# A change to a kernel

A Trainium2 kernel in Tile for eight cores. Each change is traced through the code before it is run; then its result is given, and at the end why.

## The inputs

From the reference program:

~~~python
kernel_name = 'mk_vit_tower_d1_tok_img1024_r4_e7ac50'
~~~

The reference program's inputs, by name, type and shape, before any split over the cores:

~~~text
x: bfloat16 [4, 1, 1024, 256]
L0_tok_W1: bfloat16 [256, 128]
L0_tok_b1: bfloat16 [128]
L0_tok_W2: bfloat16 [128, 1]
L0_tok_b2: bfloat16 [1]
L0_attn_ln1_g: bfloat16 [256]
L0_attn_ln1_b: bfloat16 [256]
L0_attn_ln2_g: bfloat16 [256]
L0_attn_ln2_b: bfloat16 [256]
L0_attn_att_mix_k: bfloat16 [1, 1, 256]
L0_attn_att_mix_v: bfloat16 [1, 1, 256]
L0_attn_att_mix_r: bfloat16 [1, 1, 256]
L0_attn_time_decay: bfloat16 [256]
L0_attn_time_first: bfloat16 [256]
L0_attn_Wk: bfloat16 [256, 256]
L0_attn_Wv: bfloat16 [256, 256]
L0_attn_Wr: bfloat16 [256, 256]
L0_attn_Wo: bfloat16 [256, 256]
L0_attn_ffn_mix_k: bfloat16 [1, 1, 256]
L0_attn_ffn_mix_r: bfloat16 [1, 1, 256]
L0_attn_Wk_ffn: bfloat16 [1024, 256]
L0_attn_Wr_ffn: bfloat16 [256, 256]
L0_attn_Wv_ffn: bfloat16 [256, 1024]
L0_ffn_Wg: bfloat16 [256, 1]
L0_ffn_Wq: bfloat16 [256, 256]
L0_ffn_Wk: bfloat16 [256, 256]
L0_ffn_Wv: bfloat16 [256, 256]
L0_ffn_Wo: bfloat16 [256, 256]
~~~

## The kernel

This version passes the check below.

~~~python
from contextlib import ExitStack
import numpy as np
import concourse.bass as bass
from concourse import mybir
from concourse.replica_groups import get_cc_xor_peer_info
F32 = mybir.dt.float32
F32R = mybir.dt.float32r
BF = mybir.dt.bfloat16
F16 = mybir.dt.float16
I32 = mybir.dt.int32
ALU = mybir.AluOpType
ACT = mybir.ActivationFunctionType
AX = mybir.AxisListType
ALL = [list(range(8))]
EPS = 1e-5
NEG = -1e38
TIE = 1e-30
def input_shard_spec():
    return {"x": (("core_a", "core_b"), None, None, None)}
def _core_consts():
    c = np.zeros((8, 128, 16), np.float32)
    for r in range(8):
        half = r & 1
        c[r, :, 0] = half
        c[r, :, 1] = 0.0 if half else NEG
        c[r, :, 2] = 0.0 if half else TIE
        c[r, :, 3] = TIE if half else 0.0
        if half:
            c[r, :, 4 + r - 1] = 1.0
        c[r, :, 12] = 256.0 * half
        c[r, :, 13] = -256.0 * half
        c[r, 16::32, 14] = 16.0
    return c
def kernel(tc, ins, outs):
    nc = tc.nc
    v, s, g, pe = nc.vector, nc.scalar, nc.gpsimd, nc.tensor
    x = ins["x"]
    out = outs[0].rearrange("b t c -> (b t) c")
    W = {k: a for k, a in ins.items()}
    tri = np.triu(np.ones((128, 128), np.float32), 1) * TIE
    ident = np.eye(128, dtype=np.float32)
    ramp = np.tile((511 - np.arange(512, dtype=np.float32))[None], (128, 1))
    iota = np.tile(np.arange(512, dtype=np.float32)[None], (128, 1))
    slotid = np.zeros((128, 4), np.float32)
    for st in range(4):
        slotid[:, st] = st * 128 + np.arange(128)
    sc_np = np.concatenate([ident, tri, ramp, iota, slotid], 1)
    sconst_d = nc.inline_tensor(sc_np, name="sconst")
    cconst_d = nc.inline_tensor(_core_consts(), name="cconst")
    pid = nc.sync.partition_id()
    half = pid & 1 if hasattr(pid, "__and__") else pid % 2
    with (
        tc.sbuf_pool(name="sb", bufs=1) as sb,
        tc.sbuf_pool(name="wk", bufs=2) as wk,
        ExitStack() as tc_stack,
    ):
        SHARE = {"z": "z", "z2": "z", "tok": "z", "xn": "xn", "xn2": "xn", "d1": "d", "d2": "d", "kr": "kr", "th2": "kr",
                 "ks": "ks", "base": "ks",
                 "C": "C", "big": "C", "vs": "vs", "lb": "vs", "th": "th", "Lr": "th", "X": "X", "PT": "X"}
        LATE = {"C", "big", "P", "kT", "qT", "selT", "rrow", "fin0", "fin1", "fin2", "fin3", "mqp", "mkp", "rcv16", "Vt"}
        for a_, b_ in (("xk", "xk2"), ("xr", "xr2")):
            for e_ in "hl":
                SHARE[a_ + e_] = SHARE[b_ + e_] = a_ + e_
        def T(shape, dt=F32, name=None):
            return (wb if name in LATE else sb).tile(shape, dt, name=name, tag=SHARE.get(name, name))
        def R(shape, dt, tag, bufs=2):
            return (wa if tag in SCAN else wk).tile(shape, dt, tag=tag, name=tag, bufs=bufs)
        SCAN = {"amin", "amax", "e2b", "e2", "AB", "D"}
        early = ExitStack()
        ps1 = ExitStack()
        pp_ = ps1.enter_context(tc.psum_pool(name="ps", bufs=8))
        wa = early.enter_context(tc.sbuf_pool(name="wa", bufs=1))
        def PS(shape=(128, 512), dt=F32):
            return pp_.tile(list(shape), dt, tag="ps", name="ps")
        xt = T([128, 4, 256], BF, "xt")
        nc.sync.dma_start(out=xt[:], in_=x[0, 0, bass.ds(half * 512, 512), :].rearrange("(t p) c -> p t c", p=128))
        xh = T([1, 256], BF, "xh")
        nc.sync.dma_start(out=xh[:], in_=x[0, 0, bass.ds(half * 511, 1), :])
        cc_ = T([128, 16], F32, "cc")
        nc.sync.dma_start(out=cc_[:], in_=cconst_d[bass.ds(pid, 1), :, :].rearrange("o p c -> (o p) c"))
        sc_ = T([128, 128 + 128 + 512 + 512 + 4], F32, "sc")
        nc.scalar.dma_start(out=sc_[:], in_=sconst_d[:, :])
        idf = sc_[:, 0:128]
        tri_ = sc_[:, 128:256]
        ramp_ = sc_[:, 256:768]
        iota_ = sc_[:, 768:1280]
        slotid_ = sc_[:, 1280:1284]
        vrow = T([22, 128], BF, "vrow")
        names = ["ln1_g", "ln1_b", "att_mix_k", "att_mix_v", "att_mix_r", "time_decay", "time_first",
                 "ln2_g", "ln2_b", "ffn_mix_k", "ffn_mix_r"]
        for i, n in enumerate(names):
            a = W["L0_attn_" + n]
            a = a[:] if len(a.shape) == 1 else a[0, 0, :]
            nc.scalar.dma_start(out=vrow[2 * i:2 * i + 2, :], in_=a.rearrange("(t p) -> t p", p=128))
        def load_w(name, rows, cols, eng):
            t = T([128, rows // 128, cols], BF, "w_" + name)
            eng.dma_start(out=t[:], in_=W[name].rearrange("(t p) c -> p t c", p=128))
            return t
        wk_n = load_w("L0_attn_Wk", 256, 256, nc.sync)
        wv_n = load_w("L0_attn_Wv", 256, 256, nc.sync)
        wr_n = load_w("L0_attn_Wr", 256, 256, nc.sync)
        wo_n = load_w("L0_attn_Wo", 256, 256, nc.sync)
        wkf_n = load_w("L0_attn_Wk_ffn", 1024, 256, nc.sync)
        wrf_n = load_w("L0_attn_Wr_ffn", 256, 256, nc.sync)
        wvf_n = load_w("L0_attn_Wv_ffn", 256, 1024, nc.sync)
        mq_n = load_w("L0_ffn_Wq", 256, 256, nc.sync)
        mk_n = load_w("L0_ffn_Wk", 256, 256, nc.sync)
        mv_n = load_w("L0_ffn_Wv", 256, 256, nc.sync)
        mo_n = load_w("L0_ffn_Wo", 256, 256, nc.sync)
        wg_row = T([1, 256], BF, "wg_row")
        nc.sync.dma_start(out=wg_row[:], in_=W["L0_ffn_Wg"].rearrange("c o -> o c"))
        half_m = cc_[:, 0:1]
        neg_m = cc_[:, 1:2]
        sel8 = cc_[:, 4:12]
        idb = T([128, 128], BF, "idb")
        v.tensor_copy(idb[:], idf)
        ones_b = T([128, 128], BF, "ones_b")
        g.memset(ones_b[:], 1.0)
        ones_f = T([128, 128], F32, "ones_f")
        g.memset(ones_f[:], 1.0)
        vp = PS((128, 22), BF)
        pe.transpose(vp[:], vrow[:], idb[0:22, 0:22])
        V = T([128, 22], F32, "V")
        v.tensor_copy(V[:], vp[:])
        def vec(n):
            i = names.index(n)
            return V[:, 2 * i:2 * i + 2]
        omm = T([128, 5, 2], F32, "omm")
        for i, n in enumerate(["att_mix_k", "att_mix_v", "att_mix_r", "ffn_mix_k", "ffn_mix_r"]):
            v.tensor_scalar(omm[:, i, :], vec(n), -1.0, 1.0, ALU.mult, ALU.add)
        negw = T([128, 2], F32, "negw")
        s.activation(negw[:], vec("time_decay"), ACT.Exp)
        w_ = T([128, 2], F32, "w_")
        v.tensor_scalar(w_[:], negw[:], -1.0, None, ALU.mult)
        u_ = vec("time_first")
        gm = T([128, 2], F32, "gm")
        v.tensor_scalar(gm[:], vec("ln1_g"), half_m, None, ALU.mult)
        bm = T([128, 2], F32, "bm")
        v.tensor_scalar(bm[:], vec("ln1_b"), half_m, None, ALU.mult)
        def transpose_w(nat, ot, it, name):
            t = T([128, it, ot * 128], BF, name)
            blocks = [(i, o) for i in range(it) for o in range(ot)]
            for b0 in range(0, len(blocks), 8):
                blk = blocks[b0:b0 + 8]
                p = PS((128, len(blk) * 128), BF)
                for k, (i, o) in enumerate(blk):
                    pe.transpose(p[:, k * 128:(k + 1) * 128], nat[:, o, i * 128:(i + 1) * 128], idb[:])
                flat = t[:].rearrange("p i o -> p (i o)")
                nc.any.tensor_copy(flat[:, b0 * 128:(b0 + len(blk)) * 128], p[:])
            return t
        wkT = transpose_w(wk_n, 2, 2, "wkT")
        wvT = transpose_w(wv_n, 2, 2, "wvT")
        wrT = transpose_w(wr_n, 2, 2, "wrT")
        def rsqrt(o, i):
            n = o.shape[-1]
            a = R([128, n], F32, f"rq_a{n}")
            y0 = R([128, n], I32, f"rq_i{n}")
            t1 = R([128, n], F32, f"rq_t{n}")
            v.tensor_scalar(a[:], i, EPS, None, ALU.add)
            v.tensor_scalar(y0[:], a[:].bitcast(I32), -0.5, 1597463007.0, ALU.mult, ALU.add)
            y = y0[:].bitcast(F32)
            for it in range(3):
                v.tensor_tensor(t1[:], y, y, ALU.mult)
                v.scalar_tensor_tensor(t1[:], t1[:], -0.5, a[:], ALU.mult, ALU.mult)
                v.scalar_tensor_tensor(o if it == 2 else y, t1[:], 1.5, y, ALU.add, ALU.mult)
        def stats(src, n, mv, st):
            for t in range(n):
                v.bn_stats(st[:, t, :], src(t))
                v.bn_aggr(mv[:, t, :], st[:, t, :])
        mv1 = T([128, 5, 2], F32, "mv1")
        g.memset(mv1[:], 1.0)
        st1 = T([128, 5, 6], F32, "st1")
        stats(lambda t: xt[:, t, :], 4, mv1, st1)
        v.bn_stats(st1[0:1, 4, :], xh[:])
        v.bn_aggr(mv1[0:1, 4, :], st1[0:1, 4, :])
        rs1 = T([128, 5], F32, "rs1")
        rsqrt(rs1[:], mv1[:, :, 1])
        t5 = T([128, 5], F32, "t5")
        v.tensor_tensor(t5[:], rs1[:], rs1[:], ALU.mult)
        v.tensor_tensor(t5[:], t5[:], mv1[:, :, 1], ALU.mult)
        rz = T([128, 5], F32, "rz")
        rsqrt(rz[:], t5[:])
        v.tensor_tensor(rz[:], rz[:], rs1[:], ALU.mult)
        z = T([128, 4, 256], F32, "z")
        for t in range(4):
            v.tensor_scalar(z[:, t, :], xt[:, t, :], mv1[:, t, 0:1], rz[:, t:t + 1], ALU.subtract, ALU.mult)
        zh = T([1, 256], F32, "zh")
        v.tensor_scalar(zh[:], xh[:], mv1[0:1, 4, 0:1], rz[0:1, 4:5], ALU.subtract, ALU.mult)
        X = T([128, 4, 256], F32, "X")
        for t in range(4):
            g.tensor_scalar(X[:, t, :], xt[:, t, :], mv1[:, t, 0:1], rs1[:, t:t + 1], ALU.subtract, ALU.mult)
        def to_channels(src, dst, gv, bv):
            for ct in range(2):
                p = PS()
                for t in range(4):
                    pe.transpose(p[:, t * 128:(t + 1) * 128], src[:, t, ct * 128:(ct + 1) * 128], idf)
                s.activation(dst[:, ct, 1:513], p[:], ACT.Identity, bias=bv[:, ct:ct + 1], scale=gv[:, ct:ct + 1])
        xn = T([128, 2, 513], F32, "xn")
        to_channels(z, xn, vec("ln1_g"), vec("ln1_b"))
        for ct in range(2):
            p = PS((128, 1))
            pe.transpose(p[:], zh[:, ct * 128:(ct + 1) * 128], idf[0:1, 0:1])
            s.activation(xn[:, ct, 0:1], p[:], ACT.Identity, bias=bm[:, ct:ct + 1], scale=gm[:, ct:ct + 1])
        def diff(xn_, name):
            d = T([128, 2, 512], F32, name)
            for ct in range(2):
                g.tensor_tensor(d[:, ct, :], xn_[:, ct, 0:512], xn_[:, ct, 1:513], ALU.subtract)
            return d
        def mix(xn_, d, i, name):
            hi = T([128, 2, 512], BF, name + "h")
            lo = T([128, 2, 512], BF, name + "l")
            for ct in range(2):
                xm = R([128, 512], F32, "xm", 4)
                v.scalar_tensor_tensor(xm[:], d[:, ct, :], omm[:, i, ct:ct + 1], xn_[:, ct, 1:513], ALU.mult, ALU.add)
                s.copy(hi[:, ct, :], xm[:])
                g.tensor_tensor(lo[:, ct, :], xm[:], hi[:, ct, :], ALU.subtract)
            return hi, lo
        def proj(hl, wT, m):
            p = PS()
            n = 0
            for ct in range(2):
                for a in hl:
                    pe.matmul(p[:], lhsT=wT[:, ct, m * 128:(m + 1) * 128], rhs=a[:, ct, :], start=n == 0, stop=n == 3)
                    n += 1
            return p
        d1 = diff(xn, "d1")
        xk = mix(xn, d1, 0, "xk")
        xv = mix(xn, d1, 1, "xv")
        xr = mix(xn, d1, 2, "xr")
        kp = [proj(xk, wkT, m) for m in range(2)]
        ks = T([128, 2, 512], F32, "ks")
        for ct in range(2):
            s.copy(ks[:, ct, :], kp[ct][:])
        pend = T([128, 2], F32, "pend")
        kr = T([128, 2, 512], F32, "kr")
        for ct in range(2):
            v.scalar_tensor_tensor(kr[:, ct, :], ramp_, w_[:, ct:ct + 1], ks[:, ct, :], ALU.mult, ALU.add)
            v.reduce_max(pend[:, ct:ct + 1], kr[:, ct, :], axis=AX.X)
        pall = T([128, 8, 2], F32, "pall")
        with tc.collective(replica_groups=ALL, shared_outs=[pall[:]], sems=1) as cc:
            inc = cc.remote_dma_broadcast_einops(pall[:], pend[:], remote_sem=cc.sems[0], repeat="R p f -> S p R f")
            cc.wait_inc(cc.sems[0], inc, acquire=[pall[:]])
        vs = T([128, 2, 512], F32, "vs")
        for ct in range(2):
            p = proj(xv, wvT, ct)
            s.copy(vs[:, ct, :], p[:])
        npend = T([128, 2], F32, "npend")
        v.tensor_scalar(npend[:], pend[:], -1.0, None, ALU.mult)
        ab = T([128, 2, 2], F32, "ab")
        for ct in range(2):
            ek = R([128, 512], F32, "ek")
            s.activation(ek[:], kr[:, ct, :], ACT.Exp, bias=npend[:, ct:ct + 1], accum_out=ab[:, 1, ct:ct + 1])
            ek2 = R([128, 512], F32, "ek2")
            v.scalar_tensor_tensor(ek2[:], ek[:], 1.0, vs[:, ct, :], ALU.mult, ALU.mult, accum_out=ab[:, 0, ct:ct + 1])
        aball = T([128, 8, 4], F32, "aball")
        with tc.collective(replica_groups=ALL, shared_outs=[aball[:]], sems=1) as cc:
            inc = cc.remote_dma_broadcast_einops(aball[:], ab[:].rearrange("p a b -> p (a b)"), remote_sem=cc.sems[0], repeat="R p f -> S p R f")
            cc.wait_inc(cc.sems[0], inc, acquire=[aball[:]])
        th = T([128, 2, 512], F32, "th")
        for ct in range(2):
            p = proj(xr, wrT, ct)
            s.activation(th[:, ct, :], p[:], ACT.Tanh, scale=0.5)
        def select_prev(allt, n, name):
            tmp = T([128, n, 8], F32, name + "t")
            v.tensor_tensor(tmp[:], allt[:].rearrange("p r c -> p c r"), sel8.unsqueeze(1).to_broadcast([128, n, 8]), ALU.mult)
            o = T([128, n], F32, name)
            v.reduce_sum(o[:], tmp[:], axis=AX.X)
            return o
        p0 = select_prev(pall, 2, "p0")
        PPt = T([128, 2, 513], F32, "PPt")
        v.tensor_scalar(PPt[:, :, 0], p0[:], neg_m, None, ALU.add)
        ab0 = select_prev(aball, 4, "ab0")
        rwh = T([128, 2, 512], BF, "rwh")
        rwl = T([128, 2, 512], BF, "rwl")
        for ct in range(2):
            v.tensor_tensor_scan(PPt[:, ct, 1:513], w_[:, ct:ct + 1].to_broadcast([128, 512]), ks[:, ct, :],
                                 PPt[:, ct, 0:1], ALU.add, ALU.max)
            D = R([128, 512], F32, "D")
            v.tensor_tensor(D[:], ks[:, ct, :], PPt[:, ct, 0:512], ALU.subtract)
            amin = R([128, 2, 512], F32, "amin")
            amax = R([128, 2, 512], F32, "amax")
            v.tensor_scalar(amin[:, 0, :], D[:], negw[:, ct:ct + 1], 0.0, ALU.add, ALU.min)
            v.tensor_scalar(amax[:, 0, :], D[:], negw[:, ct:ct + 1], 0.0, ALU.add, ALU.max)
            v.tensor_scalar(amin[:, 1, :], D[:], u_[:, ct:ct + 1], 0.0, ALU.add, ALU.min)
            v.tensor_scalar(amax[:, 1, :], D[:], u_[:, ct:ct + 1], 0.0, ALU.add, ALU.max)
            e1 = amax
            s.activation(e1[:], amax[:], ACT.Exp, scale=-1.0)
            e2b = R([128, 2, 512], F32, "e2b")
            s.activation(e2b[:, 1, :], amin[:, 0, :], ACT.Exp)
            e2 = R([128, 2, 512], F32, "e2")
            s.activation(e2[:, 1, :], amin[:, 1, :], ACT.Exp)
            g.tensor_tensor(e2b[:, 0, :], e2b[:, 1, :], vs[:, ct, :], ALU.mult)
            g.tensor_tensor(e2[:, 0, :], e2[:, 1, :], vs[:, ct, :], ALU.mult)
            AB = R([128, 2, 513], F32, "AB")
            for a in (1, 0):
                v.tensor_copy(AB[:, a, 0:1], ab0[:, 2 * a + ct:2 * a + ct + 1])
                v.tensor_tensor_scan(AB[:, a, 1:513], e1[:, 0, :], e2b[:, a, :], ab0[:, 2 * a + ct:2 * a + ct + 1],
                                     ALU.mult, ALU.add)
            nd = amin
            v.tensor_tensor(nd[:], AB[:, :, 0:512], e1[:, 1, :].unsqueeze(1).to_broadcast([128, 2, 512]), ALU.mult)
            v.tensor_tensor(nd[:], nd[:], e2[:], ALU.add)
            q = R([128, 512], F32, "ek")
            v.reciprocal(q[:], nd[:, 1, :])
            v.tensor_tensor(q[:], q[:], nd[:, 0, :], ALU.mult)
            rw = R([128, 512], F32, "ek2")
            v.scalar_tensor_tensor(rw[:], th[:, ct, :], 1.0, q[:], ALU.add, ALU.mult)
            s.copy(rwh[:, ct, :], rw[:])
            v.tensor_tensor(rwl[:, ct, :], rw[:], rwh[:, ct, :], ALU.subtract)
        early.close()
        wb = tc_stack.enter_context(tc.sbuf_pool(name="wb", bufs=1, reuse_waits="tile"))
        woT = transpose_w(wo_n, 2, 2, "woT")
        wkfT = transpose_w(wkf_n, 8, 2, "wkfT")
        wrfT = transpose_w(wrf_n, 2, 2, "wrfT")
        wvfT = transpose_w(wvf_n, 2, 8, "wvfT")
        x1 = T([128, 4, 256], F32, "x1")
        mv2 = T([128, 4, 2], F32, "mv2")
        st2 = T([128, 4, 6], F32, "st2")
        z2 = T([128, 4, 256], F32, "z2")
        rs2 = T([128, 4], F32, "rs2")
        def tok_proj(hl, wT, t):
            p = PS((128, 256))
            n = 0
            for ct in range(2):
                for a in hl:
                    pe.matmul(p[:], lhsT=a[:, ct, t * 128:(t + 1) * 128], rhs=wT[:, ct, :], start=n == 0, stop=n == 3)
                    n += 1
            return p
        def ln_tile(src, t, mv, st, rs, dst):
            v.bn_stats(st[:, t, :], src[:, t, :])
            v.bn_aggr(mv[:, t, :], st[:, t, :])
            rsqrt(rs[:, t:t + 1], mv[:, t, 1:2])
            v.tensor_scalar(dst[:, t, :], src[:, t, :], mv[:, t, 0:1], rs[:, t:t + 1], ALU.subtract, ALU.mult)
        for t in range(4):
            p = tok_proj((rwh, rwl), woT, t)
            v.scalar_tensor_tensor(x1[:, t, :], p[:], 0.5, X[:, t, :], ALU.mult, ALU.add)
            ln_tile(x1, t, mv2, st2, rs2, z2)
        xn2 = T([128, 2, 513], F32, "xn2")
        to_channels(z2, xn2, vec("ln2_g"), vec("ln2_b"))
        lastc = T([128, 2], F32, "lastc")
        v.tensor_copy(lastc[:], xn2[:, :, 512])
        lall = T([128, 8, 2], F32, "lall")
        with tc.collective(replica_groups=ALL, shared_outs=[lall[:]], sems=1) as cc:
            inc = cc.remote_dma_broadcast_einops(lall[:], lastc[:], remote_sem=cc.sems[0], repeat="R p f -> S p R f")
            cc.wait_inc(cc.sems[0], inc, acquire=[lall[:]])
        l0 = select_prev(lall, 2, "l0")
        v.tensor_copy(xn2[:, :, 0], l0[:])
        base = T([128, 4, 256], F32, "base")
        for t in range(4):
            g.tensor_tensor(base[:, t, :], x1[:, t, :], xt[:, t, :], ALU.add)
        d2 = diff(xn2, "d2")
        xk2 = mix(xn2, d2, 3, "xk2")
        xr2 = mix(xn2, d2, 4, "xr2")
        kfh = T([128, 8, 512], BF, "kfh")
        kfl = T([128, 8, 512], BF, "kfl")
        for f in range(8):
            p = proj(xk2, wkfT, f)
            r = R([128, 512], F32, "ek")
            s.activation(r[:], p[:], ACT.Relu)
            kf = R([128, 512], F32, "ek2")
            v.tensor_tensor(kf[:], r[:], r[:], ALU.mult)
            s.copy(kfh[:, f, :], kf[:])
            v.tensor_tensor(kfl[:, f, :], kf[:], kfh[:, f, :], ALU.subtract)
        th2 = T([128, 4, 256], F32, "th2")
        for t in range(4):
            p = tok_proj(xr2, wrfT, t)
            s.activation(th2[:, t, :], p[:], ACT.Tanh, scale=0.5)
        h2 = T([128, 4, 256], F32, "h2")
        mv3 = T([128, 4, 2], F32, "mv3")
        st3 = T([128, 4, 6], F32, "st3")
        rs3 = T([128, 4], F32, "rs3")
        tok = T([128, 4, 256], F32, "tok")
        tok16 = T([128, 8, 256], F16, "tok16")
        lg = T([128, 8], F32, "lg")
        wgb = T([128, 256], F32, "wgb")
        pw = PS((128, 256))
        pe.matmul(pw[:], lhsT=ones_b[0:1, :], rhs=wg_row[:], start=True, stop=True)
        s.copy(wgb[:], pw[:])
        for t in range(4):
            p = PS((128, 256))
            n = 0
            for f in range(8):
                for a in (kfh, kfl):
                    pe.matmul(p[:], lhsT=a[:, f, t * 128:(t + 1) * 128], rhs=wvfT[:, f, :], start=n == 0, stop=n == 15)
                    n += 1
            sk = R([128, 256], F32, "sk")
            v.scalar_tensor_tensor(sk[:], th2[:, t, :], 1.0, p[:], ALU.add, ALU.mult)
            v.scalar_tensor_tensor(h2[:, t, :], sk[:], 0.5, base[:, t, :], ALU.mult, ALU.add)
            ln_tile(h2, t, mv3, st3, rs3, tok)
            s.copy(tok16[:, t, :], tok[:, t, :])
            tw = R([128, 256], F32, "tw")
            v.scalar_tensor_tensor(tw[:], tok[:, t, :], 1.0, wgb[:], ALU.mult, ALU.mult, accum_out=lg[:, t:t + 1])
        snd16 = T([128, 4, 256], F16, "rcv16")
        rlg = T([128, 4], F32, "rlg")
        lgo = T([128, 4], F32, "lgo")
        v.tensor_copy(lgo[:], lg[:, 0:4])
        def pair_exchange(items, stream):
            with tc.collective(replica_groups=ALL, shared_outs=[d for d, _ in items], sems=len(items), stream=stream,
                               alternate_barrier_sems=True) as cc:
                for arm in tc.SwitchCoreId([mybir.EngineType.Pool], n=128):
                    peer = get_cc_xor_peer_info(arm.logical, 1, node_id_4=arm.node_id_4)
                    for i, (d, a) in enumerate(items):
                        cc.remote_dma(d, a, remote_sem=cc.sems[i], pid=peer.peer_pid, routing_id=peer.peer_routing_id,
                                      dma_engine_mask=peer.peer_dma_mask)
                for i, (d, a) in enumerate(items):
                    cc.wait_inc(cc.sems[i], 16, acquire=[d])
        pair_exchange([(rlg[:], lgo[:]), (snd16[:], tok16[:, 0:4, :])], "pair")
        v.tensor_copy(lg[:, 4:8], rlg[:])
        def tk(t):
            return tok16[:, t, :] if t < 4 else snd16[:, t - 4, :]
        lb = T([128, 8, 128], F32, "lb")
        for hf in range(2):
            v.tensor_copy(lb[:, 4 * hf:4 * hf + 4, :], lg[:, 4 * hf:4 * hf + 4].unsqueeze(2).to_broadcast([128, 4, 128]))
        Lr = T([128, 1024], F32, "Lr")
        for hf in range(2):
            p = PS()
            for t in range(4):
                pe.transpose(p[:, t * 128:(t + 1) * 128], lb[:, 4 * hf + t, :], idf)
            s.copy(Lr[:, hf * 512:(hf + 1) * 512], p[:])
        C = T([128, 8, 1024], BF, "C")
        for j in range(8):
            hf, jt = j // 4, j % 4
            lj = lg[:, j:j + 1]
            oth = slice(512, 1024) if hf == 0 else slice(0, 512)
            v.tensor_scalar(C[:, j, oth], Lr[:, oth], lj, cc_[:, 2 + hf:3 + hf], ALU.subtract, ALU.is_lt)
            b = hf * 512
            if jt > 0:
                v.tensor_scalar(C[:, j, b:b + jt * 128], Lr[:, b:b + jt * 128], lj, 0.0, ALU.subtract, ALU.is_lt)
            if jt < 3:
                v.tensor_scalar(C[:, j, b + jt * 128 + 128:b + 512], Lr[:, b + jt * 128 + 128:b + 512], lj, TIE,
                                ALU.subtract, ALU.is_lt)
            dsl = slice(b + jt * 128, b + jt * 128 + 128)
            v.scalar_tensor_tensor(C[:, j, dsl], Lr[:, dsl], lj, tri_, ALU.subtract, ALU.is_lt)
        rkp = PS((128, 8))
        for i in range(8):
            for j in range(8):
                pe.matmul(rkp[:, i:i + 1], lhsT=C[:, j, i * 128:(i + 1) * 128], rhs=ones_b[:, 0:1], start=j == 0, stop=j == 7)
        rk = T([128, 8], F32, "rk")
        v.tensor_copy(rk[:], rkp[:])
        rrp = PS()
        for j in range(8):
            pe.matmul(rrp[:], lhsT=ones_b[:], rhs=C[:, j, 0:512], start=j == 0, stop=j == 7)
        rrow = T([128, 512], F32, "rrow")
        s.copy(rrow[:], rrp[:])
        io16 = T([128, 512], F16, "io16")
        v.tensor_scalar(io16[:, 0:256], iota_[:, 0:256], cc_[:, 12:13], None, ALU.add)
        v.tensor_scalar(io16[:, 256:512], iota_[:, 256:512], cc_[:, 13:14], None, ALU.add)
        slid = T([128, 4], F32, "slid")
        v.tensor_scalar(slid[:, 0:2], slotid_[:, 0:2], cc_[:, 12:13], None, ALU.add)
        v.tensor_scalar(slid[:, 2:4], slotid_[:, 2:4], cc_[:, 13:14], None, ALU.add)
        P = T([128, 8, 512], F16, "P")
        for t in range(8):
            v.tensor_scalar(P[:, t, :], io16[:], rk[:, t:t + 1], None, ALU.is_equal)
        PT = T([128, 4, 512], BF, "PT")
        for st in range(4):
            v.tensor_scalar(PT[:, st, :], rrow[:], slid[:, st:st + 1], None, ALU.is_equal)
        selT = T([128, 2, 512], F16, "selT")
        for ct in range(2):
            p = PS()
            for t in range(8):
                pe.matmul(p[:], lhsT=tk(t)[:, ct * 128:(ct + 1) * 128], rhs=P[:, t, :], start=t == 0, stop=t == 7)
            s.copy(selT[:, ct, :], p[:])
        lgx = T([128, 8, 2], BF, "lgx")
        v.tensor_copy(lgx[:, :, 0], lg[:])
        v.tensor_tensor(lgx[:, :, 1], lg[:], lgx[:, :, 0], ALU.subtract)
        gp = PS((128, 2, 2))
        for qt in range(2):
            for t in range(8):
                pe.matmul(gp[:, qt, :], lhsT=P[:, t, qt * 128:(qt + 1) * 128], rhs=lgx[:, t, :], start=t == 0, stop=t == 7)
        gl = T([128, 2, 2], F32, "gl")
        v.tensor_copy(gl[:], gp[:])
        gate = T([128, 2], F32, "gate")
        v.tensor_tensor(gate[:], gl[:, :, 0], gl[:, :, 1], ALU.add)
        s.activation(gate[:], gate[:], ACT.Tanh, scale=0.5)
        v.tensor_scalar(gate[:], gate[:], 0.5, 0.5, ALU.mult, ALU.add)
        ps1.close()
        pa = tc_stack.enter_context(tc.psum_pool(name="pa", bufs=1))
        def PA(shape, tag, bufs, dt=F32):
            return pa.tile(list(shape), dt, tag=tag, name=tag, bufs=bufs)
        def pad_heads(nat, name):
            t = T([128, 2, 16, 32], BF, name)
            g.memset(t[:], 0.0)
            for ct in range(2):
                g.tensor_copy(t[:, ct, :, 0:16], nat[:, ct, :].rearrange("p (h d) -> p h d", d=16))
            return t
        mqp = pad_heads(mq_n, "mqp")
        mkp = pad_heads(mk_n, "mkp")
        qT = T([128, 4, 256], F16, "qT")
        kT = T([128, 4, 512], F16, "kT")
        Vt = T([128, 4, 16, 17], BF, "Vt")
        g.memset(Vt[:, :, :, 16:17], 1.0)
        mz = [T([128, 4, 32], BF, f"mz{i}") for i in range(3)]
        for m in mz:
            g.memset(m[:], 0.0)
        negi = T([128, 128], BF, "negi")
        v.tensor_scalar(negi[:], idf, -1.0 / 16, None, ALU.mult)
        for gi in range(4):
            p = PA((128, 256), "s", 3)
            for ct in range(2):
                pe.matmul(p[:], lhsT=mqp[:, ct, 4 * gi:4 * gi + 4, :].rearrange("p h d -> p (h d)"), rhs=selT[:, ct, 0:256],
                          start=ct == 0, stop=ct == 1)
            v.tensor_scalar(qT[:, gi, :], p[:], 0.25, None, ALU.mult)
            p = PA((128, 512), "st", 4)
            for ct in range(2):
                pe.matmul(p[:], lhsT=mkp[:, ct, 4 * gi:4 * gi + 4, :].rearrange("p h d -> p (h d)"), rhs=selT[:, ct, :],
                          start=ct == 0, stop=ct == 1)
            s.activation(kT[:, gi, :], p[:], ACT.Identity, bias=cc_[:, 14:15])
        for st in range(4):
            p = PA((128, 256), "st", 4)
            for ct in range(2):
                pe.matmul(p[:], lhsT=selT[:, ct, st * 128:(st + 1) * 128], rhs=mv_n[:, ct, :], start=ct == 0, stop=ct == 1)
            s.copy(Vt[:, st, :, 0:16], p[:].rearrange("p (h d) -> p h d", d=16))
        ogs = [T([128, 256], BF, f"og{i}") for i in range(4)]
        fin = [T([128, 256], BF, f"fin{t}") for t in range(4)]
        bigt = T([128, 4, 8, 256], BF, "big")
        big = [bigt[:, t, :, :] for t in range(4)]
        fp = []
        def fin_first():
            for k in range(2):
                fp.append(PA((128, 2, 256), "s", 3))
            for t in range(4):
                for st in (0, 2):
                    pe.matmul(fp[t // 2][:, t % 2, :], lhsT=PT[:, st, t * 128:(t + 1) * 128], rhs=ogs[st][:], start=st == 0 and t % 2 == 0,
                              stop=False, skip_group_check=True)
        UNITS = [(qt, gi, j) for qt in range(2) for gi in range(4) for j in range(4)]
        ops_ = PA((128, 512), "ops", 1)
        sps = {}
        qas = {}
        def s_mm(u):
            qt, gi, j = UNITS[u]
            hp = slice(32 * j, 32 * j + 32)
            sps[u] = PA((128, 512), "s", 3)
            pe.matmul(sps[u][:], lhsT=qT[hp, gi, qt * 128:qt * 128 + 128], rhs=kT[hp, gi, :], start=True, stop=True)
        def s_max(u):
            v.reduce_max(mz[(u // 4) % 3][:, UNITS[u][2], 16:17], sps.pop(u)[:], axis=AX.X)
        def aug_mm(i):
            p = ops_[:, 384:512]
            pe.matmul(p, lhsT=mz[i % 3][:].rearrange("p a b -> p (a b)"), rhs=negi[:], start=True, stop=True,
                      skip_group_check=True)
            return p
        def aug_add(i, p):
            qt, gi, _ = UNITS[4 * i]
            qas[i] = R([128, 128], F16, "qa", 3)
            v.tensor_tensor(qas[i][:], p, qT[:, gi, qt * 128:qt * 128 + 128], ALU.add)
        def st_mm(us):
            tiles = [PA((128, 4, 128), "st", 4) for _ in us]
            for kt in range(4):
                for t, u in zip(tiles, us):
                    qt, gi, j = UNITS[u]
                    hp = slice(32 * j, 32 * j + 32)
                    pe.matmul(t[:, kt, :], lhsT=kT[hp, gi, kt * 128:(kt + 1) * 128], rhs=qas[u // 4][hp, :], start=True, stop=True)
            r = []
            for t, u in zip(tiles, us):
                pT = R([128, 4, 128], BF, "pT", 5)
                s.activation(pT[:], t[:], ACT.Exp)
                r.append((u, pT))
            return r
        def pv(items):
            for u, pT in items:
                qt, gi, j = UNITS[u]
                h = 4 * gi + j
                for kt in range(4):
                    pe.matmul(ops_[:, 17 * h:17 * h + 17], lhsT=pT[:, kt, :], rhs=Vt[:, kt, h, :], start=kt == 0, stop=kt == 3,
                              skip_group_check=True)
                if h == 15:
                    post(qt)
        def post(qt):
            ops = ops_[:, 0:272].rearrange("p (h d) -> p h d", d=17)
            rec = R([128, 16], F32, "rec")
            v.reciprocal(rec[:], ops[:, :, 16])
            on = R([128, 16, 16], BF, "on")
            v.tensor_tensor(on[:], ops[:, :, 0:16], rec[:].unsqueeze(2).to_broadcast([128, 16, 16]), ALU.mult)
            onf = on[:].rearrange("p h d -> p (h d)")
            oTp = PA((128, 2, 128), "st", 4, BF)
            for ct in range(2):
                pe.transpose(oTp[:, ct, :], onf[:, ct * 128:(ct + 1) * 128], idb[:])
            oT = R([128, 2, 128], BF, "oT")
            v.tensor_copy(oT[:], oTp[:])
            p = PA((128, 256), "st", 4)
            for ct in range(2):
                pe.matmul(p[:], lhsT=oT[:, ct, :], rhs=mo_n[:, ct, :], start=ct == 0, stop=ct == 1)
            v.tensor_scalar(ogs[qt][:], p[:], gate[:, qt:qt + 1], None, ALU.mult)
            pair_exchange([(ogs[2 + qt][:], ogs[qt][:])], "pair")
        s_mm(0)
        s_mm(1)
        prev = []
        for m in range(20):
            i = m // 2 - 1
            pa_ = aug_mm(i) if m % 2 == 0 and 0 <= i < 8 else None
            if 2 * m + 2 < 32:
                s_mm(2 * m + 2)
            if 2 * m < 32:
                s_max(2 * m)
            if pa_ is not None:
                aug_add(i, pa_)
            cur = st_mm((2 * m - 6, 2 * m - 5)) if 0 <= 2 * m - 6 < 32 else []
            if 2 * m + 3 < 32:
                s_mm(2 * m + 3)
            if 2 * m + 1 < 32:
                s_max(2 * m + 1)
            pv(prev)
            prev = cur
            if m == 17:
                fin_first()
        pv(prev)
        for t in range(4):
            for st in (1, 3):
                pe.matmul(fp[t // 2][:, t % 2, :], lhsT=PT[:, st, t * 128:(t + 1) * 128], rhs=ogs[st][:], start=False, stop=st == 3,
                          skip_group_check=True)
            v.tensor_tensor(fin[t][:], fp[t // 2][:, t % 2, :], h2[:, t, :], ALU.add)
        with tc.collective(replica_groups=ALL, shared_outs=[bigt[:]], sems=4) as cc:
            incs = [cc.remote_dma_broadcast_einops(big[t], fin[t][:], remote_sem=cc.sems[t], repeat="R p f -> S p R f")
                    for t in range(4)]
            for t in range(4):
                cc.wait_inc(cc.sems[t], incs[t], acquire=[big[t]])
        for t in range(4):
            for i, eng in enumerate((nc.sync, nc.scalar)):
                eng.dma_start(out=out[i * 2048:(i + 1) * 2048, :].rearrange("(r t p) c -> t p r c", p=128, t=4)[t],
                              in_=big[t][:, 4 * i:4 * i + 4, :])
~~~

## The check

Each version is built for the chip and then run in the instruction-level simulator with its race detector on. The run must end, and the outputs must be finite and agree with the reference within bounds. A version can fail by a data race, a semaphore race, a deadlock, NaN or inf, wrong values, a read of memory that it has not written, or a refusal by the build. The simulator fills memory that was never written with NaN and refuses most reads of bytes that still belong to an earlier tile. Tile gives a tile its slot at its first write; tiles of one tag take their slots in the order in which the code first writes them, while other ready work may be reordered; a deadlock over slots is found when the kernel is built.

## Change 1, to the kernel above

~~~diff
--- before.py
+++ after.py
@@ -513,6 +513,7 @@
         fin = [T([128, 256], BF, f"fin{t}") for t in range(4)]
         bigt = T([128, 4, 8, 256], BF, "big")
         big = [bigt[:, t, :, :] for t in range(4)]
+        g.memset(bigt[:].rearrange("p t r c -> p (t r c)").bitcast(F32), 0.0)
         fp = []
         def fin_first():
             for k in range(2):
@@ -607,11 +608,19 @@
                 pe.matmul(fp[t // 2][:, t % 2, :], lhsT=PT[:, st, t * 128:(t + 1) * 128], rhs=ogs[st][:], start=False, stop=st == 3,
                           skip_group_check=True)
             v.tensor_tensor(fin[t][:], fp[t // 2][:, t % 2, :], h2[:, t, :], ALU.add)
-        with tc.collective(replica_groups=ALL, shared_outs=[bigt[:]], sems=4) as cc:
-            incs = [cc.remote_dma_broadcast_einops(big[t], fin[t][:], remote_sem=cc.sems[t], repeat="R p f -> S p R f")
-                    for t in range(4)]
+        with tc.collective(replica_groups=ALL, shared_outs=[bigt[:]], sems=4, stream="r0", alternate_barrier_sems=True) as cc:
+            for arm in tc.SwitchCoreId([mybir.EngineType.Pool], n=128):
+                r = arm.logical % 8
+                peer = get_cc_xor_peer_info(arm.logical, r, node_id_4=arm.node_id_4)
+                for t in range(4):
+                    cc.remote_dma(big[t][:, r, :], fin[t][:], remote_sem=cc.sems[t], pid=peer.peer_pid,
+                                  routing_id=peer.peer_routing_id, dma_engine_mask=peer.peer_dma_mask)
             for t in range(4):
-                cc.wait_inc(cc.sems[t], incs[t], acquire=[big[t]])
+                for arm in tc.SwitchCoreId([mybir.EngineType.Pool], n=128):
+                    if arm.logical % 8 == 0:
+                        n = sum(bin(get_cc_xor_peer_info(arm.logical ^ r, r, node_id_4=arm.node_id_4).peer_dma_mask).count("1")
+                                for r in range(8))
+                        cc.wait_inc(cc.sems[t], n, acquire=[big[t]])
         for t in range(4):
             for i, eng in enumerate((nc.sync, nc.scalar)):
                 eng.dma_start(out=out[i * 2048:(i + 1) * 2048, :].rearrange("(r t p) c -> t p r c", p=128, t=4)[t],
~~~

### Trace

1. The diff by hunk.
 - Hunk 1 adds `g.memset(bigt[:]...bitcast(F32), 0.0)` on GpSimd. It touches `bigt`, bf16 [128, 4, 8, 256], tag "C", pool `wb`.
 - Hunk 2a removes four `remote_dma_broadcast_einops` calls and opens a collective on stream "r0" with 4 semaphores and alternating barrier semaphores.
 - Hunk 2b adds a Pool switch. Each arm has `r = arm.logical % 8`, a peer at xor `r`, and four `remote_dma` into `big[t][:, r, :]` from `fin[t]`.
 - Hunk 2c replaces four unconditional `wait_inc` by waits emitted only under `if arm.logical % 8 == 0`, with the count summed from mask bits.
 - The eight output DMAs are unchanged.

2. Memset operand. Per partition `bigt` holds 4·8·256 = 8192 bf16 = 16384 bytes, and the view "p (t r c)" is contiguous, so the bitcast gives 4096 fp32 words starting on a tile boundary. The target is SBUF, which GpSimd may write. Fp32 zero bits are also bf16 zeros, so all 8192 elements become 0.0. The operand is legal.

3. Slot of the memset. Does the earlier first write of `big` collide with `C`? `SHARE` maps both to tag "C", and `C` is 8·1024·2 = 16384 bytes, so the slot does not grow. `C` is read last by `pe.matmul(rkp[...])` and `pe.matmul(rrp[:], ..., rhs=C[:, j, 0:512])`. Both precede `P` and `PT`, and neither depends on `big`. The memset can therefore wait for those readers without a cycle. Order of first writes is `C`, then `big`, as in the code.

4. Memset against remote writes on the receiver. Could an arriving row land before the memset and be wiped? The memset is a tracked write of `bigt`, and the collective names `shared_outs=[bigt[:]]`, the declaration under which the replaced broadcast also received remote bytes. The memset stands in program order before that collective, with two `pair_exchange` calls between them on Pool. How the ready signals are built is not printed. The printed declaration covers the whole tile, so no unordered write shows.

5. Destinations, by hand, with logical cores 0 to 7.
 - Core 0: `r` = 0, peer 0^0 = 0, writes row 0 of core 0.
 - Core 1: `r` = 1, peer 1^1 = 0, writes row 1 of core 0.
 - Core 5: `r` = 5, peer 5^5 = 0, writes row 5 of core 0.
 - Core 7: `r` = 7, peer 7^7 = 0, writes row 7 of core 0.

 Every sender targets core 0. Each writes [128, 256] bf16 per `t`, matching `fin[t]`. Rows are disjoint, so no two senders overlap. Core 0 ends with rows 0 to 7 for all four `t`.

6. What cores 1 to 7 receive. `x ^ (x % 8)` for x = 0..7 is always 0, so no call names core 1 to 7 as destination. The removed broadcast used `repeat="R p f -> S p R f"` and filled `big` on every core. On core 3, for example, even its own row stays unsent locally: row 3 of its `big` is only ever written by the memset. Its whole `big` is 0.0 when the output DMAs run.

7. Semaphore counts on core 0. For each `t`, `n` sums the set bits of the mask from core `arm.logical ^ r` at xor `r`, over r = 0..7. With `arm.logical` = 0 that is senders 0 to 7 toward core 0, the same calls as in step 5. If each mask has 16 bits, `n` = 128, and eight copies at 16 each give 128, consistent with the passing `wait_inc(cc.sems[i], 16, ...)` for one copy. Whether a narrower mask posts only as many increments as its bits, and whether xor 0 is accepted, is not decided by the printed lines.

8. Can the wait pass early? The Trainium skill's DMA page says completion is counted per engine and that only the full increment means the data landed. Several copies do share `cc.sems[t]`, the case it warns about. The only wait asks for the total of all eight, so no partial sum satisfies it. Each `t` has its own semaphore. That suspicion fails to become a race.

9. Removed waits on cores 1 to 7. The four `wait_inc` per core went. Does this hang or race? Nothing increments their data semaphores and nothing writes their `big` remotely, so there is nothing to miss. Their output DMAs read after the memset, which is a tracked write of the same tile. This gives no NaN and no unwritten read; the bytes are clean zeros.

10. Output. The loop `eng.dma_start(out=out[i * 2048:(i + 1) * 2048, :]..., in_=big[t][:, 4 * i:4 * i + 4, :])` is under no core condition. Each core writes all 4096 rows of its output. Cores 1 to 7 thus write 4096·256 zeros, while core 0 writes the right tower output. The file has `input_shard_spec` for `x` and no output spec that would make core 0 the sole owner. The previous version produced the full result on every core. The line selecting which cores are compared is not shown.

11. Other neighbours. The earlier exchanges on stream "pair" are untouched. Stream "r0" is used once, so its alternating barrier semaphores see no reuse. `fin[t]` is written before the collective and not overwritten later. The Pool switch form matches that in `pair_exchange`.

12. Weighing. Core 0's path holds together: disjoint rows, a full-count wait and a cleared buffer. The certain difference on every schedule is step 6: seven of eight cores output finite zeros in place of the result. Should all cores be compared, that fails as wrong values; should only core 0 be read, the version would pass. A miscounted mask causing a hang is a smaller possibility. The forecast is wrong values on cores 1 to 7.

Verdict before the run: it gives wrong values (chance of passing: 30 in 100).

### Result

The version passed the check.

## Why change 1 passed

A near version read memory that it had not written, or went out of bounds:

~~~text
concourse.bass_interp.WorkerFailure: Worker process crashed during simulation: 2 (exit code 1), 3 (exit code 1), 4 (exit code 1), 7 (exit code 1), 8 (exit code 1)
Worker 2 raised RuntimeError: Attempt to read data for sbuf tensor big_1481 (id: 215) accessed memory that's potentially conflicting with
- C_1227 (line 65, id: 187)
(The other workers' errors are in this exception's `raised`, and on stderr.)
~~~

From that version to this one:

~~~diff
--- before.py
+++ after.py
@@ -514,4 +514,5 @@
         bigt = T([128, 4, 8, 256], BF, "big")
         big = [bigt[:, t, :, :] for t in range(4)]
+        g.memset(bigt[:].rearrange("p t r c -> p (t r c)").bitcast(F32), 0.0)
         fp = []
         def fin_first():
~~~

The riskiest place is `big` on cores 1 to 7. Every `remote_dma` into `big` goes to `arm.logical ^ (arm.logical % 8)`, which is core 0 for cores 0 to 7, yet all eight cores run the output DMAs `in_=big[t][:, 4 * i:4 * i + 4, :]`. Without a local write those DMAs read a tile that shares tag "C" with the rank matrix.

The near version differs only by lacking `g.memset(bigt[:]...bitcast(F32), 0.0)`. Its run stopped with a read of `big_1481` "potentially conflicting with" `C_1227`, so the bytes still belonged to `C`. The message thus names both tiles. The deciding rule is stated under the check: the simulator refuses most reads of bytes that still belong to an earlier tile, and the near version's read was refused. The memset covers all 16384 bytes per partition on every core, so ownership passes to `big` before the read.

Core 0 gets eight disjoint rows. Its declared count `n` sums all eight senders, and the reads through `acquire=[big[t]]` wait for it. The other arms announce no count, and the join pads their semaphores up to the largest count, so the later output DMAs do not hang. Cores 1 to 7 then write zeros. The run accepted that; that their outputs are not held to the full result is likely.

On a chip. No chip run of this version is shown, and a pass in the simulator leaves that open.

The trace in hindsight. Step 12 went wrong, resting on steps 6 and 10. It named both cases and bet that every core's output is compared, although step 10 had noted that the selection is not shown. The printed code leaned the other way. The peer at xor `r` makes core 0 the only receiver, the new `if arm.logical % 8 == 0` declares a count for it alone, and the memset serves only cores that receive nothing. Before the change each core wrote the same full 4096 rows, so one copy holds the whole result.

Step 9 is false in "Nothing increments their data semaphores": the join pads them to the largest count over the arms. It also treats the removed `wait_inc` calls as executed waits. They are declarations, and the `acquire` buffers' later reads carry the wait. Its finding of clean zeros stands, and it is the reason the near version's fault is absent here. Steps 5, 7 and 8 recount correctly.

To carry over. When a broadcast becomes a gather to one core, check what each non-receiving core still reads from the shared tile and which local line writes it first. A read on such a core of bytes that still belong to an earlier tile is in most cases a fault, whereas different finite output there is a fault only if that core's output is compared.
